# A change to a kernel

A Trainium2 kernel in raw Bass. Each change is traced through the code before it is run; then its result is given, and at the end why.

## The inputs

From the reference program:

~~~python
kernel_name = 'mk_gnn_preln_d4_gnn_r32_72e0b2'
~~~

The reference program's inputs, by name, type and shape:

~~~text
x: float32 [3125, 128]
src: int32 [53125]
dst: int32 [53125]
edge_attr_64: float32 [53125, 64]
edge_type_20: int32 [53125]
edge_weight: float32 [53125]
L0_gnn_W1: float32 [192, 128]
L0_gnn_b1: float32 [128]
L0_gnn_W2: float32 [128, 128]
L0_gnn_b2: float32 [128]
L0_gnn_U1: float32 [256, 128]
L0_gnn_c1: float32 [128]
L0_gnn_U2: float32 [128, 128]
L0_gnn_c2: float32 [128]
L1_gnn_W: float32 [128, 128]
L1_gnn_b: float32 [128]
L1_gnn_bn_gamma: float32 [128]
L1_gnn_bn_beta: float32 [128]
L1_gnn_ln_gamma: float32 [128]
L1_gnn_ln_beta: float32 [128]
L2_gnn_relation_embed: float32 [20, 128]
L3_gnn_qkv_w: float32 [384, 128]
L3_gnn_qkv_b: float32 [384]
L3_gnn_out_w: float32 [128, 128]
L3_gnn_out_b: float32 [128]
~~~

## The kernel

This version passes the check below. Parts that the changes do not touch are left out, as marked.

~~~python
from contextlib import ExitStack, contextmanager
import concourse.bass as bass
from concourse import mybir
F32 = mybir.dt.float32
BF16 = mybir.dt.bfloat16
I32 = mybir.dt.int32
ALU = mybir.AluOpType
ACT = mybir.ActivationFunctionType
AX = mybir.AxisListType
P = 128
BIG = 1.0e30
PART = 2
# ... lines 13 to 17 left out
def program(nc, x_in, src, dst, attr, etype, eweight, W1, b1, W2, b2, U1, c1, U2, c2, gW, gb, bn_g, bn_b,
            ln_g, ln_b, rel, qkv_w, qkv_b, out_w, out_b, out):
    N, D = x_in.shape
    E, A = attr.shape
    NREL = rel.shape[0]
    WN = 125
    NW = N // WN
    EJ = E // WN
# ... lines 26 to 28 left out
    T = -(-((E + NW * (P - 1)) // P) // PER_TURN) * PER_TURN
# ... lines 30 to 48 left out
            def sb(name, shape, dt=F32):
                return ctx.enter_context(nc.sbuf_tensor(f"{title}_{name}", shape, dt))
# ... lines 51 to 53 left out
    def pipeline(eng, steps):
        furthest = max(ahead for ahead, _ in steps)
        peeled = -(-furthest // PARTS)
        def straight(parts):
            for at in parts:
                for ahead, f in steps:
                    if 0 <= at + ahead < NQ:
                        f((at + ahead) // PARTS, (at + ahead) % PARTS)
        straight(range(-furthest, 0))
        with eng.Fori(0, TURNS - peeled) as g:
            for p in range(PARTS):
                for ahead, f in steps:
                    f(g + (p + ahead) // PARTS, (p + ahead) % PARTS)
        straight(range((TURNS - peeled) * PARTS, NQ))
    def split_parts(link, x, out3, part_f, rest):
# ... lines 69 to 72 left out
        link(v.tensor_tensor(rest, x, part_f, ALU.subtract))
# ... lines 74 to 76 left out
        link(v.tensor_tensor(rest[b[2], :], rest[b[2], :], part_f[b[2], :], ALU.subtract))
# ... lines 78 to 85 left out
    with outer:
        PS = outer.enter_context(nc.psum_tensor("PS", [P, 8 * 512], F32))
        def bank(b, parts, cols, at=0):
            return PS[0:parts, b * 512 + at:b * 512 + at + cols]
# ... lines 90 to 96 left out
        ident = keep("ident", [P, P])
# ... lines 98 to 103 left out
        iota = keep("iota", [P, P])
# ... lines 105 to 124 left out
        rows1 = keep("rows1", [1, 3, D])
        c1col = keep("c1col", [D, 1])
        vecs = keep("vecs", [WN, 6, D])
        qkvb = keep("qkvb", [1, 3 * D])
        with stage("places") as (sb, sem):
            raw = sb("raw", [P, 4, D])
            relraw = sb("relraw", [96, D])
# ... lines 132 to 138 stand in the diff
            TQ = T // 4
            tcol = sb("tcol", [TQ, 4])
            onehot = sb("onehot", [WN, NW, EJ], BF16)
            cum_all = sb("cum", [P, NW * EJ])
            cum = cum_all[0:WN, :]
            cumw = cum[:, :].rearrange("p (w j) -> p w j", j=EJ)
            kf = H[:, :, :].rearrange("p w d -> p (w d)")[:, 0:5 * EJ].rearrange("p (i j) -> p i j", i=5)
            ki = sb("ki", [WN, EJ], I32)
            place = sb("place", [WN, 2, EJ], I32)
            small = sb("small", [WN, 10, NW])
            smalli = sb("smalli", [WN, 2, NW], I32)
            wcmp = sb("wcmp", [TQ, 4, NW])
            wval = sb("wval", [TQ, 4])
            wvali = sb("wvali", [TQ, 2, 4], I32)
            meta = sb("meta", [WN, EJ, 9])
            RING = 17
            HALF = [(0, 9), (9, 8)]
            CHUNKS = EJ // RING
            assert CHUNKS * RING == EJ and TQ <= P
            rowbuf = sb("rowbuf", [WN, RING, ROW])
            smallbuf = sb("smallbuf", [WN, RING, 5])
# ... lines 160 to 171 stand in the diff
            counted, summed = sem("counted"), sem("summed")
            wins, wins_out, wins_in = sem("wins"), sem("wins_out"), sem("wins_in")
            dve_link, placed = sem("dve_link"), sem("placed")
# ... lines 175 to 181 stand in the diff
                    sp.wait_ge(zero_ready, 1)
                    for i, a in enumerate((dst, src, etype)):
                        sp.dma_start(keys[:, i, :], a.rearrange("(p j) -> p j", p=WN)).then_inc(loaded, 16)
                    sp.dma_start(wts[:, :], eweight.rearrange("(p j) -> p j", p=WN)).then_inc(loaded, 16)
                    sp.wait_ge(zero_ready, 1)
                    z = zeros[:, :].unsqueeze(1).broadcast_to([P, T // ZT, ZT * ROW])
                    sp.dma_start(dst_rows.rearrange("(l g t) c -> l g (t c)", l=P, t=ZT), z).then_inc(zeroed, 16)
                    plain = [(X[:, :, :], by_window(x_in)), (W1a[:, :], W1[0:D, :]), (W1b[:, :], W1[D:D + A, :]),
                             (W2s[:, :], W2), (U1a[:, :], U1[0:D, :]), (U1b[:, :], U1[D:2 * D, :]), (U2s[:, :], U2),
                             (gWs[:, :], gW), (raw[:, 3, :], out_w),
                             (rows1[:, 0, :], b2.unsqueeze(0)), (rows1[:, 1, :], c2.unsqueeze(0)),
                             (rows1[:, 2, :], b1.unsqueeze(0)), (qkvb[:, :], qkv_b.unsqueeze(0)),
                             (c1col[:, :], c1.unsqueeze(1)),
                             (raw[:, 0:3, :], qkv_w.rearrange("(i p) d -> p i d", p=P))]
                    plain += [(relraw[32 * i:32 * i + NREL, :], rel) for i in range(3)]
                    plain += [(vecs[:, i, :], a.partition_broadcast(WN)) for i, a in enumerate((gb, bn_g, bn_b, ln_g, ln_b, out_b))]
                    for o, a in plain:
                        sp.dma_start(o, a).then_inc(weights_in, 16)
                    sp.wait_ge(wins, 2)
# ... lines 201 to 207 left out
                    def load(c):
                        for h, (lo, n) in enumerate(HALF):
                            if not isinstance(c, int):
                                sp.wait_ge(scattered[h], c * (16 * n))
                            sp.dma_start(rowbuf[:, lo:lo + n, 0:A], at[:, bass.ds(c * RING + lo, n), :]).then_inc(attr_in[h], 16)
# ... lines 213 to 215 left out
                    for h, (lo, n) in enumerate(HALF):
                        sp.wait_ge(scattered[h], 16 * n * CHUNKS)
                    sp.wait_ge(weights_in, 16 * len(plain))
                @block.gpsimd
                def _(pool):
                    pool.memset(ones[:, :], 1.0).then_inc(const_made, 1)
                    for t in (iota, iota1):
                        pool.iota(t[:, :], [[1, P]], base=0 if t is iota else 1, channel_multiplier=0,
                                  allow_small_or_imprecise_dtypes=True).then_inc(const_made, 1)
                    pool.iota(wcol[:, :], [[1, NW]], base=0, channel_multiplier=0,
                              allow_small_or_imprecise_dtypes=True).then_inc(const_made, 1)
                    pool.iota(tcol[:, :], [[1, 4]], base=0, channel_multiplier=4,
                              allow_small_or_imprecise_dtypes=True).then_inc(const_made, 1)
                    pool.iota(lane[:, :], [[0, 1]], base=0, channel_multiplier=1,
# ... lines 230 to 236 stand in the diff
                                       pattern=[[1, P]], channel_multiplier=-1).then_inc(consts, 1)
                    pool.wait_ge(zeroed, 16)
                    def send(c):
                        for h, (lo, n) in enumerate(HALF):
                            pool.wait_ge(staged, c * 2 + (h + 1))
                            pool.sem_inc(staged_seen, 1)
                            pool.wait_ge(attr_in[h], c * 16 + 16)
                            pool.sem_inc(staged_seen, 1)
                            for j in range(lo, lo + n):
                                pool.indirect_dma_start(
                                    out=dst_rows, in_=rowbuf[:, j, :], in_offset=None,
                                    out_offset=bass.IndirectOffsetOnAxis(ap=placebuf[:, j:j + 1], axis=0)
# ... lines 249 to 251 left out
                @block.scalar
                def _(act):
                    act.wait_ge(turned, 1)
                    act.copy(qkvT[:, :], bank(0, P, 3 * D)).then_inc(turned_out, 1)
                    act.copy(outT[:, :], bank(1, P, D)).then_inc(turned_out, 1)
                    act.wait_ge(placed, 1)
                    def put(c):
# ... lines 259 to 268 stand in the diff
                        put(c)
# ... lines 270 to 286 stand in the diff
                        for s in range(RING):
                            pe.wait_ge(spotted, c * RING + (s + 1))
                            spot = spots[:, s % SLOTS, :]
                            for i in range(3):
                                last = nc.tensor.matmul(bank(CODE_BANK[i], P, T), spot[:, T + i * P:T + (i + 1) * P],
                                                        spot[:, 0:T], start=False, stop=False)
                            last.then_inc(spots_used, 1)
                    for i in range(3):
                        last = nc.tensor.matmul(bank(CODE_BANK[i], P, T), zeros_b[:, 0:P], zeros_b[:, :], start=False, stop=True)
                    last.then_inc(decoded_in, 1)
                @block.vector
                def _(dve):
                    link = Chain(dve, dve_link)
                    v = nc.vector
                    v.memset(relraw[:, :], 0.0)
                    v.memset(zeros_b[:, :], 0.0)
                    v.memset(zeros[:, :], 0.0).then_inc(zero_ready, 1)
                    link(v.memset(meta[:, :, :], 0.0))
# ... lines 305 to 311 stand in the diff
                    for k in range(2):
                        link(v.tensor_copy(kv, keys[:, k, :]))
                        if k == 1:
                            link(v.tensor_copy(meta[:, :, 0], kv))
                        link(v.tensor_scalar(ki[:, :], kv, 1.0 / WN, None, ALU.mult))
                        link(v.tensor_copy(hi, ki[:, :]))
                        link(v.scalar_tensor_tensor(out=lo, in0=hi, scalar=-float(WN), in1=kv, op0=ALU.mult, op1=ALU.add))
                        for op, bound, sign in ((ALU.is_lt, 0.0, -1.0), (ALU.is_ge, float(WN), 1.0)):
                            link(v.tensor_scalar(fix, lo, bound, sign, op, ALU.mult))
                            link(v.tensor_tensor(hi, hi, fix, ALU.add))
                            link(v.scalar_tensor_tensor(out=lo, in0=fix, scalar=-float(WN), in1=lo, op0=ALU.mult, op1=ALU.add))
                        if k == 0:
                            link(v.tensor_scalar(meta[:, :, 1], lo, 1.0, None, ALU.add))
                        else:
                            link(v.tensor_scalar(fix, lo, 1.0, 32.0, ALU.add, ALU.mult))
                            link(v.tensor_copy(lo, keys[:, 2, :]))
                            link(v.tensor_tensor(fix, fix, lo, ALU.add))
                            link(v.tensor_copy(lo, keys[:, 0, :]))
                            link(v.scalar_tensor_tensor(out=fix, in0=fix, scalar=4096.0, in1=lo, op0=ALU.mult, op1=ALU.add))
                            link(v.tensor_copy(place[:, 1, :], fix))
# ... lines 332 to 339 stand in the diff
                        link(v.tensor_copy(ends, cumw[:, :, EJ - 1]))
                        link(v.tensor_copy(count[:, 0:1], ends[:, 0:1]))
                        v.tensor_tensor(count[:, 1:NW], ends[:, 1:NW], ends[:, 0:NW - 1], ALU.subtract).then_inc(counted, 1)
                        dve.wait_ge(summed, k + 1)
                        total = bank(4 + k, WN, NW)
                        link(v.tensor_scalar(smalli[:, 0, :], total, float(P - 1), None, ALU.add))
                        link(v.tensor_scalar(smalli[:, 1, :], smalli[:, 0, :], 7, None, ALU.arith_shift_right))
                        link(v.tensor_copy(tiles, smalli[:, 1, :]))
                        link(v.tensor_tensor_scan(tcum, tiles, tiles, 0.0, ALU.add, ALU.max))
                        if k == 0:
                            link(v.tensor_scalar(last_tile[:, :], tcum[0:1, :], -1.0, 0.0, ALU.add, ALU.max))
                        link(v.tensor_tensor(off, tcum, tiles, ALU.subtract))
                        link(v.tensor_scalar(off, off, float(P), -1.0, ALU.mult, ALU.add))
# ... lines 353 to 360 stand in the diff
                        link(v.tensor_copy(fix, place[:, k, :]))
                        link(v.scalar_tensor_tensor(out=lo, in0=fix, scalar=-float(P), in1=acc_place, op0=ALU.mult, op1=ALU.add))
# ... lines 363 to 388 stand in the diff
                    v.tensor_copy(ones_b[:, :], ones[:, :])
                    v.tensor_copy(ident_b[:, :], ident[:, :])
                    v.tensor_scalar(ident128[:, :], ident[:, :], float(P), None, ALU.mult)
                    v.tensor_scalar(lane_diag[:, :], ident[:, :], lane[:, 0:1], None, ALU.mult)
                    dve.wait_ge(weights_in, 16 * 24)
                    hi_, rest = relpart[:, 0, :], relpart[:, 1, :]
                    split_parts(link, relraw[:, :], relS, hi_, rest)
                    code, codei = cum_all[:, 0:T], cum_all[:, T:2 * T].bitcast(I32)
                    parti = cum_all[:, 2 * T:3 * T].bitcast(I32)
                    dve.wait_ge(decoded_in, 1)
                    link(v.tensor_copy(code, bank(CODE_BANK[2], P, T)))
                    for i, unit in ((1, 256.0), (0, 65536.0)):
                        link(v.scalar_tensor_tensor(out=code, in0=bank(CODE_BANK[i], P, T), scalar=unit, in1=code,
                                                    op0=ALU.mult, op1=ALU.add))
                    link(v.tensor_copy(codei, code))
                    for i, shift, mask in ((0, 0, 4095), (1, 12, 31), (2, 17, 127)):
                        link(v.tensor_scalar(parti, codei, shift, mask, ALU.arith_shift_right, ALU.bitwise_and))
# ... lines 406 to 411 left out
        def over_windows(col):
            return col.unsqueeze(2).broadcast_to([WN, NW, D])
        def over_nodes(row):
            return row.unsqueeze(1).broadcast_to([WN, NW, D])
        mean, var, std, rstd = (stat[:, i, :] for i in range(4, 8))
        def normalise(dve, link, squared, rooted, n, src_, eps=1e-5):
# ... lines 418 to 420 left out
            link(v.tensor_tensor(aux[:, :, :], src_, over_windows(mean), ALU.subtract))
# ... lines 422 to 434 left out
        def product(title, source, weight, bias, width, prepare, prepare_root, finish, store, at_end=None):
            with stage(title) as (sb, sem):
# ... lines 437 to 440 left out
                picked, turned, turned_out = sem("picked"), sem("turned"), sem("turned_out")
                mixed, finished, stored = sem("mixed"), sem("finished"), sem("stored")
                stride = 256 if width <= 256 else 512
                with nc.Block() as block:
                    @block.vector
                    def _(dve):
                        link = Chain(dve, link_sem)
                        prepare(dve, link, squared, rooted)
                        dve.sem_inc(ready, 1)
                        dve.sem_inc(finished, 1)
# ... lines 451 to 457 left out
                    def _(act):
                        prepare_root(act, squared, rooted)
                        act.wait_ge(ready, 1)
                        with act.Fori(0, NW // BATCH) as g:
                            act.wait_ge(turned, g + 1)
                            act.copy(st[:, :, :], source[:, bass.ds(g * BATCH, BATCH), :]).then_inc(picked, 1)
                            act.wait_ge(turned, g + 2)
                            act.wait_ge(mixed, g + 1)
                            act.copy(hT[:, :, :], banks(0, 256, BATCH, D, WN)).then_inc(turned_out, 1)
                    @block.tensor
                    def _(pe):
                        pe.sem_inc(turned, 1)
                        pe.sem_inc(mixed, 1)
                        with pe.Fori(0, NW // BATCH) as g:
# ... lines 472 to 474 left out
                            last.then_inc(turned, 1)
                            pe.wait_ge(turned_out, g + 1)
# ... lines 477 to 492 left out
        def edge_pass(kind, table, meta, off, name):
            with stage(name) as (sb, sem):
# ... lines 495 to 499 left out
                    S = sb("S", [P, PARTS, PART, WN])
# ... lines 501 to 505 left out
                s_ready, turned, turned_out, mixed, used = (sem("s_ready"), sem("turned"), sem("turned_out"),
# ... lines 507 to 567 left out
                with nc.Block() as block:
                    @block.gpsimd
                    def _(pool):
                        def gather(g, p):
                            pool.wait_ge(idx_ready, part(g, p) + 1)
                            pool.sem_inc(idx_seen, 1)
# ... lines 574 to 581 left out
                    def _(sp):
                        if kind == "mlp":
                            def fetch(g, p):
                                sp.wait_ge(turned, part(g, p) + 1)
# ... lines 586 to 588 left out
                        if kind == "score":
# ... lines 590 to 592 left out
                            for p in range(PARTS):
                                sp.sem_inc(stored[p], 16)
# ... lines 595 to 597 left out
                        if kind == "attend":
# ... lines 599 to 601 left out
                            pipeline(sp, [(0, fetch_v)])
                    @block.scalar
                    def _(act):
                        if kind != "gcn":
                            act.sem_inc(turned_out, 2)
                        act.sem_inc(made, MSGS)
                        if AHEAD:
                            act.sem_inc(meta_ready, PARTS)
                        if kind not in ("mlp", "attend"):
                            act.wait_ge(index_made, 1)
                        def pick(g, p):
# ... lines 613 to 615 left out
                            if kind == "mlp":
                                act.wait_ge(rows_in[p], g * 16 + 16)
                                act.copy(slot[:, p, :], rows[:, p, :, A]).then_inc(idx_ready, 1)
                            else:
                                act.copy(slot[:, p, :], index[:, tile(g, p)]).then_inc(idx_ready, 1)
                        def pick_meta(g, p):
                            act.wait_ge(released, part(g, p) + 1)
                            if kind == "gcn":
                                act.copy(lanes[:, p, :], meta[:, tile(g, p), 1])
                            m = rows[:, p, :, A:ROW] if kind == "mlp" else meta[:, tile(g, p), :]
                            act.copy(mslot[:, p, :, :], m).then_inc(meta_ready, 1)
                        def evacuate(g, p):
                            q = part(g, p)
                            parts = {"mlp": A, "rel": 96}.get(kind, WN)
                            act.wait_ge(turned, q + (1 + AHEAD))
                            act.wait_ge(mixed, q + 1)
                            act.copy(lt[0:parts, p % 2, :, :], turned_at(p, parts) if kind == "mlp" else turned_b(p, parts)).then_inc(turned_out, 1)
                        def relu(g, p):
# ... lines 634 to 637 left out
                            act.copy(hm[:, p % MSGS, :, D], mslot[:, p, :, 2]).then_inc(made, 1)
                        def exponent(g, p):
# ... lines 640 to 642 left out
                            nc.scalar.activation(hm[:, p % MSGS, :, D:D + HEADS], dsc[:, p % MSGS, :, :], ACT.Exp,
                                                 scale=float(HD) ** -0.5).then_inc(made, 1)
                        def copy_nodes(g, p):
                            act.wait_ge(s_ready, part(g, p) + 1)
                            act.wait_ge(turned, part(g, p) + 1)
                            act.copy(Sb[:, p, :, :], S[:, p, :, :]).then_inc(nodes_ready, 1)
                        def save_sorted(g, p):
                            act.wait_ge(mixed, part(g, p) + 3)
                            act.copy(tmeta[:, tile(g, p), :], mixed_at(p, P, 2)).then_inc(used, 1)
                        def pick_scores(g, p):
# ... lines 653 to 657 left out
                            t = bass.ds(n * G, G)
                            act.copy(dsel[:, s, 0, :, :], scores[:, t, :])
                            act.copy(dsel[:, s, 1, :, :], tmeta[:, t, 1].unsqueeze(2).broadcast_to([P, G, HEADS])).then_inc(picked, 1)
                        def evacuate_lanes(g, p):
                            if p % GROUP == GROUP - 1:
                                act.wait_ge(lanes_turned, group(g, p) + 1)
                                act.copy(dlT[:, p // GROUP, :], bank(0, R, P, P)).then_inc(dl_out, 1)
                        def evacuate_maxima(g, p):
                            if p % GROUP == GROUP - 1:
                                act.wait_ge(back, group(g, p) + 1)
                                act.wait_ge(kept, group(g, p) + 1)
                                act.copy(mrhs[:, p // GROUP, :, 0:HEADS],
                                         bank(1, P, R).rearrange("e (t h) -> e t h", t=G)).then_inc(back_out, 1)
                        if kind == "score":
                            act.wait_ge(cleared, 2)
                            act.sem_inc(back_out, 1)
                        if kind == "mlp":
                            pipeline(act, [(8, pick), (6, pick_meta), (4, evacuate), (2, relu)])
                        elif kind == "gcn":
                            act.sem_inc(used, PARTS)
                            pipeline(act, [(8, pick), (6, pick_meta), (2, save_sorted)])
                        elif kind == "score":
                            pipeline(act, [(18, pick), (16, pick_meta), (14, evacuate), (11, pick_scores), (9, evacuate_lanes),
                                           (6, evacuate_maxima)])
# ... lines 682 to 688 stand in the diff
                        if AHEAD:
                            pe.sem_inc(turned, PARTS)
                        if kind != "score":
                            pe.sem_inc(released, PARTS)
                        if kind == "rel":
                            pe.wait_ge(cleared, 1)
                        def turn(g, p):
                            q = part(g, p)
                            pe.wait_ge(turned_out, q + 1)
                            if kind == "mlp":
                                pe.wait_ge(rows_in[p], g * 16 + 16)
                                pe.sem_inc(pe_seen, 1)
                            else:
                                pe.wait_ge(nodes_ready if kind == "attend" else s_ready, q + 1)
                            for k in range(PART):
                                if kind == "mlp":
                                    last = nc.tensor.transpose(turned_at(p, A)[:, k, :], rows[:, p, k, 0:A], ident[:, :])
# ... lines 706 to 709 left out
                            last.then_inc(turned, 1)
                        def spread_keys(g, p):
                            pe.wait_ge(turned_out, part(g, p) + 1)
                            pe.wait_ge(meta_ready, part(g, p) + 1)
                            for k in range(PART):
                                o = turned_at(p, P)[:, k, :]
                                nc.tensor.matmul(o, lanes[:, p, k:k + 1].broadcast_to([P, P]), ident128[:, :], start=True, stop=False)
                                last = nc.tensor.matmul(o, ones_b[:, :], lane_diag[:, :], start=False, stop=True)
                            last.then_inc(turned, 1)
                        regs = [pe.alloc_register(f"{name}_pe_window{i}") for i in range(MSGS * PART)]
                        def mix(g, p):
                            q = part(g, p)
                            if kind in ("score", "attend") and p % MSGS == 0:
                                pe.load(regs, off[0:1, bass.ds(g * PER_TURN + p * PART, MSGS * PART)])
                            at = [pe.snap(regs[p % MSGS * PART + k], min_val=0, max_val=(NW - 1) * PITCH) for k in range(PART)] if kind in ("score", "attend") else None
                            pe.wait_ge(turned_out, q + 3)
                            pe.wait_ge(used, q + PARTS - 1)
                            for k in range(PART):
# ... lines 728 to 734 left out
                                elif kind == "score":
                                    for i in range(3):
                                        last = nc.tensor.matmul(mixed_at(p, P, D)[:, k, :], lhs[0:WN, :],
                                                                QM3[:, i, bass.ds(at[k], D)], start=(i == 0), stop=(i == 2))
                                else:
                                    last = nc.tensor.matmul(mixed_at(p, P, 3 * HEADS)[:, k, :], lhs[0:WN, :],
                                                            QM3[:, :, bass.ds(at[k] + D, HEADS)], start=True, stop=True)
                            last.then_inc(mixed, 1)
                        def total(g, p):
# ... lines 744 to 758 left out
                        def turn_scores(g, p):
# ... lines 760 to 763 left out
                            pe.sem_inc(pe_seen, 1)
                            pe.wait_ge(picked, n + 1)
                            pe.sem_inc(pe_seen, 1)
                            nc.tensor.transpose(bank(0, R, P), dsel[:, s, 0, :, :].rearrange("e t h -> e (t h)"), ident[:, :])
                            nc.tensor.transpose(bank(0, R, P, P), dsel[:, s, 1, :, :].rearrange("e t h -> e (t h)"),
                                                ident[:, :]).then_inc(lanes_turned, 1)
                        def turn_back(g, p):
# ... lines 771 to 774 left out
                            pe.sem_inc(pe_seen, 1)
                            pe.wait_ge(scanned, n + 2)
                            pe.sem_inc(pe_seen, 1)
                            nc.tensor.transpose(bank(1, P, R), best[:, s, :], ident[0:R, 0:R]).then_inc(back, 1)
# ... lines 779 to 782 left out
                            pe.wait_ge(runs_ready, part(g, p) + (1 + 2 * GROUP))
                            for i in range(p % GROUP * PART, (p % GROUP + 1) * PART):
                                last = nc.tensor.matmul(spread_at(p)[:, i * (HEADS + 1):(i + 1) * (HEADS + 1)], S8[:, s, i, :],
                                                        mrhs[:, s, i, :], start=True, stop=True)
                            last.then_inc(spread, 1)
                        if kind == "score":
                            pe.wait_ge(off_ready, 1)
# ... lines 790 to 796 stand in the diff
                        if kind not in ("mlp", "attend"):
                            v.tensor_copy(index[:, :], meta[:, :, 0]).then_inc(index_made, 1)
                        if kind == "score":
                            v.memset(first[:, :, :], 1.0).then_inc(cleared, 1)
                            v.memset(mrhs[:, :, :, :], 1.0).then_inc(cleared, 1)
                            v.tensor_copy(off_f[:, :], off[:, :]).then_inc(off_ready, 1)
                            dve.wait_ge(off_spread, 1)
                            link = Chain(dve, link2)
                            link(v.tensor_copy(window_of[:, :], bank(7, WN, T)))
# ... lines 806 to 808 left out
                            dve.sem_inc(kept, 2)
                            dve.sem_inc(runs_ready, 2 * GROUP)
                            dve.sem_inc(scanned, 1)
                        else:
                            v.memset(hm[:, :, :, :], 1.0).then_inc(cleared, 1)
                            v.memset(acc[:, :, :], 0.0).then_inc(cleared, 1)
                            dve.sem_inc(added, 4)
                        dve.wait_ge(cleared, 2)
                        if kind != "gcn":
                            dve.sem_inc(used, PARTS)
                        if kind == "gcn":
                            dve.sem_inc(turned_out, 2)
                        if kind == "score":
                            dve.sem_inc(released, PARTS)
                        if kind == "attend":
                            dve.sem_inc(msg_ready, PARTS)
                        def one_hot(g, p):
# ... lines 826 to 830 left out
                            if kind == "gcn":
                                for k in range(PART):
                                    last = v.tensor_scalar(S[:, p, k, :], iota1[:, 0:WN], mslot[:, p, k, 1:2],
                                                           mslot[:, p, k, 2:3], ALU.is_equal, ALU.mult)
                            else:
                                last = v.tensor_tensor((Sb if kind == "score" else S)[:, p, :, :], iota1[:, 0:WN].unsqueeze(1).broadcast_to([P, PART, WN]),
                                                       dl(p).unsqueeze(2).broadcast_to([P, PART, WN]), ALU.is_equal)
                            if kind == "rel":
                                last = v.tensor_tensor(toh[:, p, :, :].rearrange("e k (c r) -> e k c r", c=3),
                                                       iota[:, 0:32].unsqueeze(1).unsqueeze(1).broadcast_to([P, PART, 3, 32]),
                                                       mslot[:, p, :, 1:2].unsqueeze(2).broadcast_to([P, PART, 3, 32]), ALU.is_equal)
                            last.then_inc(s_ready, 1)
                        def sort_tile(g, p):
                            q = part(g, p)
                            dve.wait_ge(turned, q + 1)
# ... lines 846 to 851 left out
                            v.tensor_tensor(lt[:, p % 2, :, :], iota[:, :].unsqueeze(1).broadcast_to([P, PART, P]),
                                            rank[:, p % 2, :].unsqueeze(2).broadcast_to([P, PART, P]),
                                            ALU.is_equal).then_inc(turned_out, 1)
# ... lines 855 to 866 left out
                        def score(g, p):
# ... lines 868 to 872 left out
                            dve.sem_inc(product_done, 1)
# ... lines 874 to 876 left out
                        def join_greatest(g, p):
# ... lines 878 to 880 left out
                        def shift(g, p):
# ... lines 882 to 884 left out
                            v.tensor_tensor(dsc[:, p % MSGS, :, :], scores[:, tile(g, p), :], dmax[:, p % MSGS, :, :],
                                            ALU.subtract).then_inc(shifted, 1)
                        def weigh(g, p):
# ... lines 888 to 890 left out
                            for k in range(PART):
                                last = v.tensor_tensor(
                                    hm[:, p % MSGS, k, 0:D].rearrange("e (h d) -> e h d", h=HEADS),
                                    gbuf[:, p, k, :].rearrange("e (h d) -> e h d", h=HEADS),
                                    hm[:, p % MSGS, k, D:D + HEADS].unsqueeze(2).broadcast_to([P, HEADS, HD]), ALU.mult)
# ... lines 896 to 898 left out
                        def add_up(g, p):
                            q = part(g, p)
                            if p % MSGS == 0:
                                dve.load(regs, off[0:1, bass.ds(g * PER_TURN + p * PART, MSGS * PART)])
                                at[:] = [dve.snap(r, min_val=0, max_val=(NW - 1) * PITCH) for r in regs]
                            dve.wait_ge(released, q + PARTS + 1)
                            for k in range(PART):
                                dve.wait_ge(added, q * 2 + (k + 3))
                                a = acc[:, k, bass.ds(at[p % MSGS * PART + k], WIDTH)]
                                v.tensor_tensor(a, summed_at(p, WIDTH)[:, k, :], a, ALU.add).then_inc(added, 1)
                        def scan(g, p):
# ... lines 910 to 917 left out
                            v.tensor_tensor_scan(best[:, s, :], reset[:, s, :], bank(0, R, P), 0.0, ALU.add,
# ... lines 919 to 921 left out
                        def run_nodes(g, p):
                            s, t = p // GROUP, slice(p % GROUP * PART, (p % GROUP + 1) * PART)
                            v.tensor_tensor(S8[:, s, t, :], iota1[:, 0:WN].unsqueeze(1).broadcast_to([P, PART, WN]),
                                            dsel[:, s, 1, t, 0].unsqueeze(2).broadcast_to([P, PART, WN]),
                                            ALU.is_equal).then_inc(runs_ready, 1)
                        def keep_best(g, p):
# ... lines 928 to 932 left out
                            v.tensor_scalar(gap[:, s, :], m[:, HEADS, :], 1.0, -1.0, ALU.min, ALU.add).then_inc(gap_ready, 1)
                            dve.wait_ge(gap_ready, n + 1)
                            v.scalar_tensor_tensor(out=cand[:, :, bass.ds(n * G, G)],
                                                   in0=gap[:, s, :].unsqueeze(1).broadcast_to([WN, HEADS, G]),
                                                   scalar=BIG, in1=m[:, 0:HEADS, :], op0=ALU.mult, op1=ALU.add).then_inc(kept, 1)
                        pipeline(dve, {"mlp": [(5, one_hot), (2, add_gathered), (0, add_up)],
# ... lines 939 to 945 stand in the diff
                            greatest.n = 2
                            for h in range(HEADS):
                                greatest(v.tensor_tensor_scan(cand[:, h, :], window_reset[:, :], cand[:, h, :], 0.0, ALU.add, ALU.max))
                            with dve.Fori(0, NW // 5) as g:
                                dve.load(regs[0:5], last_tile[0:1, bass.ds(g * 5, 5)])
                                ends = [dve.snap(r, min_val=0, max_val=T - 1) for r in regs[0:5]]
                                for i in range(5):
                                    v.tensor_copy(qmw[:, bass.ds(g * 5 + i, 1), D:D + HEADS],
                                                  cand[:, :, bass.ds(ends[i], 1)].rearrange("p h t -> p t h")).then_inc(gap_ready, 1)
# ... lines 955 to 958 left out
        product("rows0", H, W1a[:, :], rows1[:, 2, :], D, first_norm, lambda act, s, r: root(act, s, r, 1),
                lambda g, rows, _: nc.vector.tensor_copy(aux[:, bass.ds(g * BATCH, BATCH), :], rows),
                lambda _: [(by_window(tab_p), aux[:, :, :])])
        edge_pass("mlp", tab_p, None, off_d, "layer0")
        with stage("update0") as (sb, sem):
# ... lines 964 to 967 left out
            agg_ready, st_ready, turned, a_out, h_out = (sem("agg_ready"), sem("st_ready"), sem("turned"), sem("a_out"),
# ... lines 969 to 972 left out
            with nc.Block() as block:
                @block.vector
                def _(dve):
                    v = nc.vector
                    v.tensor_scalar(dmeta[:, 0:T, 3], dmeta[:, 0:T, 1], float(P), lane[:, 0:1], ALU.mult, ALU.add).then_inc(keyed, 1)
                    dve.sem_inc(added, 1)
                    with dve.Fori(0, NW // BATCH) as g:
                        w = bass.ds(g * BATCH, BATCH)
# ... lines 981 to 984 left out
                        dve.wait_ge(turned, g + 1)
# ... lines 986 to 989 left out
                def _(act):
                    with act.Fori(0, NW // BATCH) as g:
                        act.wait_ge(added, g + 1)
                        act.copy(st[:, :, :], H[:, bass.ds(g * BATCH, BATCH), :]).then_inc(st_ready, 1)
                        act.wait_ge(turned, g + 1)
                        act.copy(aT[:, :, :], banks(0, 256, BATCH, D, WN)).then_inc(a_out, 1)
                        act.copy(cT[:, :, :], banks(6, 128, BATCH, 1, WN)).then_inc(a_out, 1)
                        act.wait_ge(mixed2, g + 1)
                        act.copy(aT[:, :, :], banks(0, 256, BATCH, D, WN)).then_inc(mixed2_out, 1)
# ... lines 999 to 1001 left out
                def _(pe):
                    with pe.Fori(0, NW // BATCH) as g:
                        pe.wait_ge(agg_ready, g + 1)
                        pe.wait_ge(st_ready, g + 1)
                        for i in range(BATCH):
                            nc.tensor.transpose(bank(0, D, WN, i * 256), agg[:, i, 0:D], ident[0:WN, 0:WN])
                            nc.tensor.transpose(bank(3, D, WN, i * 256), st[:, i, :], ident[0:WN, 0:WN])
                            last = nc.tensor.transpose(bank(6, 1, WN, i * 128), agg[:, i, D + 1:D + 2], ident[0:WN, 0:WN])
                        last.then_inc(turned, 1)
                        pe.wait_ge(a_out, g * 2 + 2)
                        for i in range(BATCH):
                            nc.tensor.matmul(bank(0, D, WN, i * 256), W2s[:, :], aT[:, i, :], start=True, stop=False)
                            last = nc.tensor.matmul(bank(0, D, WN, i * 256), rows1[:, 0, :], cT[:, i, :], start=False, stop=True)
# ... lines 1015 to 1017 left out
                        for i in range(BATCH):
                            nc.tensor.matmul(bank(3, D, WN, i * 256), U1a[:, :], hT[:, i, :], start=True, stop=False)
                            last = nc.tensor.matmul(bank(3, D, WN, i * 256), U1b[:, :], aT[:, i, :], start=False, stop=True)
                        last.then_inc(mixed1, 1)
                        pe.wait_ge(relu_out, g + 1)
                        for i in range(BATCH):
                            nc.tensor.matmul(bank(0, WN, D, i * 256), uT[:, i, :], U2s[:, :], start=True, stop=False)
# ... lines 1025 to 1040 left out
        with stage("update1") as (sb, sem):
            link_sem, squared, rooted, summed = sem("link"), sem("squared"), sem("rooted"), sem("summed")
            elu_in, elu_out, col_in, stored, done = sem("elu_in"), sem("elu_out"), sem("col_in"), sem("stored"), sem("done")
            brow = sb("brow", [WN, 4, D])
            with nc.Block() as block:
                @block.vector
                def _(dve):
# ... lines 1048 to 1063 left out
                    v.tensor_scalar(brow[:, 1, :], bank(1, WN, D), 1.0 / N, 1e-5, ALU.mult, ALU.add).then_inc(squared, 1)
# ... lines 1065 to 1076 left out
                    dve.sem_inc(done, 1)
# ... lines 1078 to 1097 left out
        def hop_end(title, last_hop, table_out):
            with stage(title) as (sb, sem):
                link_sem, squared, rooted, stored, done = sem("link"), sem("squared"), sem("rooted"), sem("stored"), sem("done")
                with nc.Block() as block:
                    @block.vector
                    def _(dve):
# ... lines 1104 to 1117 left out
                        dve.sem_inc(done, 1)
# ... lines 1119 to 1185 left out
~~~

## The check

Each version is built for the chip and then run in the instruction-level simulator with its race detector on. The run must end, and the outputs must be finite and agree with the reference within bounds. A version can fail by a data race, a semaphore race, a deadlock, NaN or inf, wrong values, a read of memory that it has not written, or a refusal by the build. The simulator fills memory that was never written with NaN and refuses most reads of bytes that still belong to an earlier tile. The race detector takes semaphore waits and drains, with what follows from them, as order. Queue order serves between TensorE's matmuls and transposes, except in the row-tile case below; on another engine it does not order a compute instruction's write after an earlier compute instruction's read, whatever the distance. It also counts as data races, when nothing orders them, two engines on one PSUM bank and 32-partition quadrant, reads included; two matmuls from different row tiles of one tiling mode into one bank and quadrant; and two Pool instructions in which different Q7 cores both read or both write the same 16 partitions, the cores being counted from each operand's start partition. A wait on an engine's compute instruction covers its earlier compute instructions. Most reads of SBUF or PSUM bytes last written under another tensor's name are refused, padding included.

## Change 1, to the kernel above

~~~diff
--- before.py
+++ after.py
@@ -132,7 +132,7 @@
             relpart = sb("relpart", [96, 2, D])
             keys = sb("keys", [WN, 3, EJ], I32)
             wts = sb("wts", [WN, EJ])
-            ZT = 8
+            ZT = 4
             zeros = sb("zeros", [P, ZT * ROW])
             lower = sb("lower", [P, P])
             wcol = sb("wcol", [WN, NW])
@@ -160,12 +160,14 @@
             placebuf = sb("placebuf", [WN, RING], I32)
             tiles_b = sb("tiles_b", [WN, T], BF16)
             zeros_b = sb("zeros_b", [WN, T], BF16)
+            iota_b = sb("iota_b", [WN, P], BF16)
+            hi_b = sb("hi_b", [WN, EJ], BF16)
             SLOTS = HALF[0][1]
             LAG = HALF[1][1]
             CODE = T + 3 * P
             assert T <= 512 and SLOTS * CODE <= NW * EJ and NREL <= 32 and N <= 4096
             spots = onehot[:, :, :].rearrange("p w j -> p (w j)")[:, 0:SLOTS * CODE].rearrange("p (s c) -> p s c", c=CODE)
-            CODE_BANK = (6, 7, 0)
+            CODE_BANK = (6, 7, 2)
             loaded, zero_ready, zeroed = sem("loaded"), sem("zero_ready"), sem("zeroed")
             const_made, consts = sem("const_made"), sem("consts")
             weights_in, turned, turned_out = sem("weights_in"), sem("turned"), sem("turned_out")
@@ -175,7 +177,7 @@
             attr_in = [sem(f"attr_in{h}") for h in range(2)]
             scattered = [sem(f"scattered{h}") for h in range(2)]
             staged, staged_seen = sem("staged"), sem("staged_seen")
-            spotted, spots_used, decoded_in = sem("spotted"), sem("spots_used"), sem("decoded_in")
+            codes_in, spotted, spots_used, decoded_in = sem("codes_in"), sem("spotted"), sem("spots_used"), sem("decoded_in")
             with nc.Block() as block:
                 @block.sync
                 def _(sp):
@@ -230,7 +232,9 @@
                               allow_small_or_imprecise_dtypes=True).then_inc(const_made, 1)
                     pool.iota(tiles_b[:, :], [[1, T]], base=-(T // 2), channel_multiplier=0,
                               allow_small_or_imprecise_dtypes=True).then_inc(const_made, 1)
-                    pool.wait_ge(const_made, 7)
+                    pool.iota(iota_b[:, :], [[1, P]], base=0, channel_multiplier=0,
+                              allow_small_or_imprecise_dtypes=True).then_inc(const_made, 1)
+                    pool.wait_ge(const_made, 8)
                     pool.affine_select(out=ident[:, :], in_=ones[:, :], compare_op=ALU.is_equal, fill=0.0, base=0,
                                        pattern=[[-1, P]], channel_multiplier=1).then_inc(consts, 1)
                     pool.affine_select(out=lower[:, :], in_=ones[:, :], compare_op=ALU.is_gt, fill=0.0, base=0,
@@ -259,10 +263,8 @@
                         for h, (lo, n) in enumerate(HALF):
                             if not isinstance(c, int):
                                 act.wait_ge(scattered[h], c * (16 * n))
-                                act.wait_ge(spotted, c * RING + (lo + n - RING))
                             j = bass.ds(c * RING + lo, n)
                             act.copy(rowbuf[:, lo:lo + n, A:ROW], meta[:, j, 0:4])
-                            act.copy(smallbuf[:, lo:lo + n, :], meta[:, j, 4:9])
                             act.copy(placebuf[:, lo:lo + n], place[:, 0, j]).then_inc(staged, 1)
                     put(0)
                     with act.Fori(1, CHUNKS) as c:
@@ -270,17 +272,17 @@
                 @block.tensor
                 def _(pe):
                     pe.wait_ge(consts, 2)
-                    pe.wait_ge(weights_in, 16 * 24)
-                    for i in range(3):
-                        nc.tensor.transpose(bank(0, P, D, i * D), raw[:, i, :], ident[:, :])
-                    nc.tensor.transpose(bank(1, P, D), raw[:, 3, :], ident[:, :]).then_inc(turned, 1)
                     for k in range(2):
+                        if k == 1:
+                            pe.wait_ge(weights_in, 16 * 24)
+                            for i in range(3):
+                                nc.tensor.transpose(bank(0, P, D, i * D), raw[:, i, :], ident[:, :])
+                            nc.tensor.transpose(bank(1, P, D), raw[:, 3, :], ident[:, :]).then_inc(turned, 1)
                         pe.wait_ge(counted, k + 1)
                         nc.tensor.matmul(bank(2 + k, WN, NW), lower[0:WN, 0:WN], small[:, 1, :], start=True, stop=True)
                         nc.tensor.matmul(bank(4 + k, P, NW), ones[0:WN, :], small[:, 1, :], start=True,
                                          stop=True).then_inc(summed, 1)
-                    pe.wait_ge(turned_out, 2)
-                    pe.wait_ge(placed, 1)
+                    pe.wait_ge(placed, 2)
                     for i in range(3):
                         nc.tensor.matmul(bank(CODE_BANK[i], P, T), zeros_b[:, 0:P], zeros_b[:, :], start=True, stop=False)
                     with pe.Fori(0, CHUNKS) as c:
@@ -305,7 +307,7 @@
                     for m in (dmeta, smeta, tmeta):
                         link(v.memset(m[:, T:T + PER_TURN, :], 0.0))
                     link(v.memset(smeta[:, 0:T, 3], 0.0))
-                    dve.wait_ge(const_made, 7)
+                    dve.wait_ge(const_made, 8)
                     dve.wait_ge(loaded, 64)
                     link(v.tensor_copy(meta[:, :, 2], wts[:, :]))
                     kv, hi, lo, fix, acc_place = (kf[:, i, :] for i in range(5))
@@ -332,8 +334,10 @@
                             for i, (shift, mask) in enumerate(((16, 255), (8, 255), (0, 255))):
                                 link(v.tensor_scalar(ki[:, :], place[:, 1, :], shift, mask, ALU.arith_shift_right, ALU.bitwise_and))
                                 link(v.tensor_copy(meta[:, :, 6 + i], ki[:, :]))
-                        link(v.tensor_tensor(onehot[:, :, :], hi.unsqueeze(1).broadcast_to([WN, NW, EJ]),
-                                             wcol[:, :].unsqueeze(2).broadcast_to([WN, NW, EJ]), ALU.is_equal))
+                        link(v.tensor_copy(hi_b[:, :], hi))
+                        for w in range(NW):
+                            last = v.tensor_scalar(onehot[:, w, :], hi_b[:, :], wcol[:, w:w + 1], None, ALU.is_equal)
+                        link(last)
                         flat = onehot[:, :, :].rearrange("p w j -> p (w j)")
                         link(v.tensor_tensor_scan(cum[:, :], flat, flat, 0.0, ALU.add, ALU.max))
                         ends, count, tiles, tcum, off = (small[:, i, :] for i in range(5))
@@ -353,8 +357,10 @@
                         link(v.tensor_tensor(off, off, bank(2 + k, WN, NW), ALU.add))
                         link(v.tensor_tensor(off, off, ends, ALU.subtract))
                         link(v.tensor_tensor(off, off, count, ALU.add))
-                        link(v.tensor_tensor(cumw, cumw, off.unsqueeze(2).broadcast_to([WN, NW, EJ]), ALU.add))
-                        link(v.tensor_tensor(cumw, cumw, onehot[:, :, :], ALU.mult))
+                        for w in range(NW):
+                            last = v.scalar_tensor_tensor(out=cumw[:, w, :], in0=cumw[:, w, :], scalar=off[:, w:w + 1],
+                                                          in1=onehot[:, w, :], op0=ALU.add, op1=ALU.mult)
+                        link(last)
                         link(v.tensor_reduce(acc_place, cumw.rearrange("p w j -> p j w"), AX.X, ALU.add))
                         link(v.tensor_copy(ki[:, :], acc_place))
                         link(v.tensor_scalar(place[:, k, :], ki[:, :], 7, None, ALU.arith_shift_right))
@@ -363,26 +369,27 @@
                         if k == 0:
                             link(v.scalar_tensor_tensor(out=place[:, 0, :], in0=lo, scalar=float(T), in1=fix, op0=ALU.mult,
                                                         op1=ALU.add))
+                            dve.sem_inc(placed, 1)
                         else:
                             link(v.tensor_copy(meta[:, :, 5], lo))
                             link(v.tensor_scalar(meta[:, :, 4], fix, float(T // 2), None, ALU.subtract))
+                            dve.sem_inc(placed, 1)
                         link(v.tensor_tensor(wcmp[:, :, :], tcum[0:TQ, :].unsqueeze(1).broadcast_to([TQ, 4, NW]),
                                              tcol[:, :].unsqueeze(2).broadcast_to([TQ, 4, NW]), ALU.is_le))
                         link(v.tensor_reduce(wval[:, :], wcmp[:, :, :], AX.X, ALU.add))
                         v.tensor_scalar(wvali[:, k, :], wval[:, :], float(NW - 1), float(PITCH), ALU.min,
                                         ALU.mult).then_inc(wins, 1)
-                    dve.wait_ge(wins, 2)
-                    dve.sem_inc(placed, 1)
                     dve.sem_inc(spots_used, LAG)
                     with dve.Fori(0, CHUNKS) as c:
                         for h, (lo_, n) in enumerate(HALF):
-                            dve.wait_ge(staged, c * 2 + (h + 1))
+                            v.tensor_copy(smallbuf[:, lo_:lo_ + n, :], meta[:, bass.ds(c * RING + lo_, n), 4:9]).then_inc(codes_in, 1)
+                            dve.wait_ge(codes_in, c * 2 + (h + 1))
                             for s in range(lo_, lo_ + n):
                                 dve.wait_ge(spots_used, c * RING + (s + 1))
                                 spot = spots[:, s % SLOTS, :]
                                 v.tensor_scalar(spot[:, 0:T], tiles_b[:, :], smallbuf[:, s, 0:1], None, ALU.is_equal)
                                 for i in range(3):
-                                    last = v.tensor_scalar(spot[:, T + i * P:T + (i + 1) * P], iota[0:WN, :], smallbuf[:, s, 1:2],
+                                    last = v.tensor_scalar(spot[:, T + i * P:T + (i + 1) * P], iota_b[:, :], smallbuf[:, s, 1:2],
                                                            smallbuf[:, s, 2 + i:3 + i], ALU.is_equal, ALU.mult)
                                 last.then_inc(spotted, 1)
                     dve.wait_ge(consts, 2)
@@ -682,7 +689,7 @@
                         elif kind == "rel":
                             pipeline(act, [(8, pick), (6, pick_meta), (4, evacuate)])
                         else:
-                            pipeline(act, [(10, pick_meta), (8, copy_nodes), (7, evacuate), (4, exponent)])
+                            pipeline(act, [(9, pick_meta), (7, copy_nodes), (6, evacuate), (3, exponent)])
                     @block.tensor
                     def _(pe):
                         pe.sem_inc(mixed, 2)
@@ -790,7 +797,7 @@
                             nc.tensor.matmul(bank(7, WN, T), ones[0:1, 0:WN], off_f[:, :], start=True, stop=True).then_inc(off_spread, 1)
                         pipeline(pe, {"mlp": [(4, turn), (3, mix), (1, total)], "rel": [(4, turn), (3, mix), (1, total)],
                                       "gcn": [(4, spread_keys), (2, mix), (1, total)], "score": [(14, turn), (13, mix), (10, turn_scores), (7, turn_back), (1, spread_maxima)],
-                                      "attend": [(7, turn), (6, mix), (1, total)]}[kind])
+                                      "attend": [(6, turn), (5, mix), (1, total)]}[kind])
                     @block.vector
                     def _(dve):
                         v = nc.vector
@@ -939,7 +946,7 @@
                                        "gcn": [(5, one_hot), (3, sort_tile), (0, add_up)],
                                        "rel": [(5, one_hot), (2, times_relation), (0, add_up)],
                                        "score": [(15, one_hot), (12, score), (8, scan), (3, run_nodes), (0, keep_best)],
-                                       "attend": [(9, one_hot), (5, join_greatest), (4, shift), (2, weigh), (0, add_up)]}[kind])
+                                       "attend": [(8, one_hot), (4, join_greatest), (3, shift), (2, weigh), (0, add_up)]}[kind])
                         if kind == "score":
                             dve.wait_ge(kept, GROUPS + 2)
                             greatest = Chain(dve, cleared)
~~~

### Trace

1. The diff, hunk by hunk:
- `ZT` goes 8 to 4: `zeros` halves and the zero-fill DMA's shape changes.
- `iota_b` and `hi_b` (bf16) are added; `CODE_BANK` becomes (6, 7, 2).
- A new semaphore `codes_in` is added.
- Pool: one more iota, and its wait on `const_made` goes 7 to 8.
- ACT `put`: the `spotted` wait and the `smallbuf` copy are removed.
- PE: the weight transposes move to k == 1; `turned_out` 2 is dropped; `placed` is awaited at 2.
- DVE: its wait on `const_made` goes to 8; the one-hot is built per window from `hi_b`; `cumw` is built per window by `scalar_tensor_tensor`.
- DVE: `placed` is incremented in both k passes; `wins` 2 is no longer awaited; `smallbuf` is filled on DVE; code spots use `iota_b`.
- The "attend" stage offsets drop by one on ACT, PE and DVE.

2. `ZT`. The view `"(l g t) c -> l g (t c)"` with t=4 needs 4 to divide T. T was split by 8 before, and `TQ = T // 4` is in use. The source repeats `zeros[P, 4*ROW]` T//4 times, the same total. The division closes it.

3. New constants. `iota_b` holds 0..127 and `hi_b` holds window numbers (N at most 4096 and WN 125, so at most 32 windows), all exact in bf16. The increments are ones 1, iota and iota1 2, wcol, tcol, lane, tiles_b: 7, plus `iota_b`: 8. Both waits say 8. Together the new tensors take 256 + 2*EJ bytes a partition, and `zeros` gives back 16*ROW bytes; a total cannot be formed from the printed lines.

4. Is bank 2 free for codes? It holds `bank(2 + k, WN, NW)` of k=0, read by DVE at `link(v.tensor_tensor(off, off, bank(2 + k, WN, NW), ALU.add))`. PE's zero matmul now follows `pe.wait_ge(placed, 2)`, incremented in pass k=1 after linked instructions, so that read is covered. Banks 0 and 1 are written only by the transposes and read by ACT here, so the dropped `turned_out` wait no longer guards a printed access in this block.

5. Does `link` wait at once? Its body is left out. The printed `count[:, 1:NW]` instruction reads `ends` right after a linked copy, with no other wait, so it needs an immediate wait; `dve.sem_inc(placed, 1)` after links is then ordered after them.

6. One-hot and `cumw` loops. NW unlinked instructions write disjoint `onehot[:, w, :]`; `link(last)` waits on the last and covers the earlier ones. The k=1 rewrite of `onehot` comes after k=0's linked reduce. `cumw[:, w, :]` is updated in place, each w reading its own slice; scalars `wcol[:, w:w+1]` and `off[:, w:w+1]` are fp32 [P, 1] operands. Add then mult gives the old two-step result.

7. `smallbuf` on DVE: is a rewrite ordered after earlier reads? Queue order does not serve for that. At trip 1, h=0 writes slots 0..8. The preceding wait is trip 0, s=16: `spots_used` at 17, of which LAG=8 was given in advance, so 9 PE increments, for s=0..8; each followed `spotted`, incremented after DVE's reads. That is exactly enough. At h=1, trip 1, the preceding wait is 17+9=26, 18 real, covering all of trip 0's 17. A middle trip c shifts both by 17c. The read after write is closed by `dve.wait_ge(codes_in, c * 2 + (h + 1))`: 1, 2, then 3, 4.

8. Dropped `dve.wait_ge(wins, 2)`. It also kept `placed` behind both passes. `wvali` is consumed behind `sp.wait_ge(wins, 2)`. `wval` is rewritten in k=1 after many link waits that cover k=0's read. That use of the wait closes.

9. Who waits on `placed` at 1? ACT: `act.wait_ge(placed, 1)` is unchanged, then `put`. Previously the single increment followed both passes; now value 1 arrives at the end of k=0. What does ACT then read? `place[:, 0, j]`, final after k=0 (`place[:, 0, :] = lo*T + fix`, linked just before the increment). Also `meta[:, j, 0:4]`, columns 0, 1, 2 and 3.

10. Who writes those columns? Column 2 comes from `wts`, before the loop. Column 1 comes under `if k == 0`. Column 0 comes from `if k == 1: link(v.tensor_copy(meta[:, :, 0], kv))`, the source node index, in pass k=1. DVE order after `placed` reaches 1: wcmp, wval, wvali, `tensor_copy(kv, keys[:, 1, :])`, then the column 0 write over all EJ. ACT's `act.copy(rowbuf[:, lo:lo + n, A:ROW], meta[:, j, 0:4])` covers column 0 of j=0..8, then 9..16.

11. Could another wait of ACT order this? Its first is `act.wait_ge(turned, 1)`. PE increments `turned` in its k == 1 branch after `counted` 1, from DVE's pass k=0, and `weights_in` 384, from DMAs that SP issues after `zero_ready`. Neither follows the k=1 column write. `counted` 2 is awaited only after the transposes that increment `turned`. The two copies of `qkvT` and `outT` wait on nothing more. So no path leads from the column 0 write to `put(0)`.

12. Could the order run the other way, the DVE write after ACT's read? In k=1 DVE waits, before that write, only on its own chain; `summed` 2 comes later and from PE. ACT's `staged` is no longer awaited by DVE. Nothing orders the pair either way.

13. Later chunks: `put(c)` waits on `scattered[h]`, incremented by Pool's scatters, which follow `staged` and `attr_in`; no DVE pass k=1 among them. The same pair stays unordered there. The Trainium skill's architecture page states that engines run in parallel and synchronise only through semaphores; a slow weight load may let column 0 land first in time, but that is not an order. If ACT were early, rows would carry the memset zero as source index: finite, wrong.

14. "attend": every printed offset drops by one except `total` (1), `weigh` (2) and `add_up` (0). Exponent(q) on ACT sits at 3, shift at 3 and weigh at 2, so weigh follows by one step; mix at 5 precedes join at 4. Much of those bodies is left out, so slot reuse cannot be settled; no cycle shows in the printed lines.

15. Weighing: the code banks, the `smallbuf` lag and the constants close. The early `placed` increment leaves ACT's read of `meta[:, j, 0:4]` unordered against DVE's k=1 write of `meta[:, :, 0]`, on every schedule as far as order goes. Wrong values are possible only under some timings, so a data race is the forecast to be met first.

Verdict before the run: it fails with a data race (chance of passing: 4 in 100).

### Result

The version failed with a data race.

~~~text
RaceCondition: Single-core race (core 0)
WRITE(places_meta) without proper synchronization with prior op READ(places_meta) which is Activation instruction #3, but this WRITE is only synchronized with Activation instructions through #0.
Prior Instruction I-218 : ACT TensorCopy wait:S[places_placed]>=1 out=[dt.float32@places_rowbuf_set+64:[[1156, 125], [68, 9], [1, 4]]] in=[dt.float32@places_meta_set:[[3825, 125], [9, 9], [1, 4]]] 
Current Instruction I-538 : DVE TensorCopy wait:S[places_dve_link]>=42 out=[dt.float32@places_meta_set:[[3825, 125], [9, 425]]] in=[dt.float32@H_set:[[3200, 125], [1, 425]]]  update:S[places_dve_link]++1
~~~

## Trying a fix

Steps 9 to 12 already found this. I-538 is DVE's k=1 copy from `kv` into `meta[:, :, 0]`, 425 elements at step 9; I-218 is ACT's `put(0)` copy of `meta[:, j, 0:4]` over nine slots, after `placed` at 1. The repair tried here finishes column 0 before that increment.

~~~diff
--- before.py
+++ after.py
@@ -311,9 +311,8 @@
                     dve.wait_ge(loaded, 64)
                     link(v.tensor_copy(meta[:, :, 2], wts[:, :]))
+                    link(v.tensor_copy(meta[:, :, 0], keys[:, 1, :]))
                     kv, hi, lo, fix, acc_place = (kf[:, i, :] for i in range(5))
                     for k in range(2):
                         link(v.tensor_copy(kv, keys[:, k, :]))
-                        if k == 1:
-                            link(v.tensor_copy(meta[:, :, 0], kv))
                         link(v.tensor_scalar(ki[:, :], kv, 1.0 / WN, None, ALU.mult))
                         link(v.tensor_copy(hi, ki[:, :]))
~~~

`dve.wait_ge(loaded, 64)` covers `keys`, and column 0 is then linked before `placed` reaches 1, so ACT's read follows it. The values are the same integers, and no tensor or semaphore is added. The k=1 pass still writes columns 4 to 8 and `place[:, 1, :]`, whose bytes ACT does not read. The remaining risk is a fault hidden behind this one: the moved "attend" offsets, whose bodies are partly left out, or a detector that treats interleaved columns coarsely. Chance of passing: 88 in 100.

The patched version passed the check.

The run confirms that the printed check accepts column 0 filled before the loop; the patched version was not run on a chip. The patch cures the fault. The early `placed` stays, and the patch adds no wait; the only cost in order is that the column 0 copy now comes ahead of the first signal. The "attend" offsets and the interleaved columns passed with it, though no run tested them alone. No other printed line needs the same repair.

## Why change 1 failed

The deciding rule is the Trainium skill's, from its architecture page: engines run in parallel and synchronise only through semaphores. Before change 1 the sole `dve.sem_inc(placed, 1)` stood after `dve.wait_ge(wins, 2)`, so both passes were finished before ACT read. A chip could be harmed (not run): an early ACT sends the memset zero as source index.

The trace in hindsight. The forecast was right. Steps 9 to 12 decided it, and the repair that they point to passed.

Step 14 is false in "every printed offset drops by one except `total` (1), `weigh` (2) and `add_up` (0)". The printed `pipeline(sp, [(0, fetch_v)])` also keeps its offset. Step 7's "A middle trip c shifts both by 17c" is off by one trip: counted from trip 1 the shift is 17(c-1), and its conclusion stands.

Step 5 inferred the hidden link wait; the message shows `S[places_dve_link]>=42`. Step 13 is false in "no DVE pass k=1 among them" and "The same pair stays unordered there". `load` is defined, and so called, after `sp.wait_ge(wins, 2)`, which DVE meets after the column 0 write. Its DMAs increment the `attr_in` that Pool awaits before each scatter. The increments of `scattered` are left out. If they come from Pool's scatters, as step 13 takes them to, a later `put(c)`, which waits on `scattered[h]`, is ordered, and only `put(0)` races.

Step 14 also rested on left-out bodies. The patched version keeps the new "attend" offsets, the code banks, the constants and the `smallbuf` copy on DVE, and it passed, so those doubts are settled for the check. It also still writes columns 4 to 8 of `meta` in pass k=1, so the check did not need them apart from the columns that ACT reads. The trace named no second fault, and none showed.

To carry over. When a semaphore increment moves earlier, or its wait value is now met earlier, list every buffer and column that each waiter then reads, and check that no later pass of the producer still writes them, unless another wait orders that write against the read and the reader gets the value it needs.
